# A change to a kernel

A Trainium2 kernel in raw Bass. Each change is traced through the code before it is run; then its result is given, and at the end why.

## The inputs

The reference program's inputs, by name, type and shape:

~~~text
x: float32 [32, 128, 128]
ctx_1024: float32 [32, 128, 128]
mask_1_bf0: bool [1]
mask_BxS2_fk0: float32 [32, 128]
L0_xattn_Wq: float32 [128, 128]
L0_xattn_Wk: float32 [128, 128]
L0_xattn_Wv: float32 [128, 128]
L0_xattn_Wo: float32 [128, 128]
L0_ffn_g1: float32 [128]
L0_ffn_be1: float32 [128]
L0_ffn_mix_w: float32 [128, 128]
L0_ffn_mix_b: float32 [128]
L0_ffn_g2: float32 [128]
L0_ffn_be2: float32 [128]
L0_ffn_router_w: float32 [128, 8]
L0_ffn_w1: float32 [8, 128, 512]
L0_ffn_b1: float32 [8, 512]
L0_ffn_w2: float32 [8, 512, 128]
L0_ffn_b2: float32 [8, 128]
L1_xattn_Wq: float32 [128, 128]
L1_xattn_Wk: float32 [128, 128]
L1_xattn_Wv: float32 [128, 128]
L1_xattn_Wo: float32 [128, 128]
L1_ffn_w1: float32 [512, 128]
L1_ffn_b1: float32 [512]
L1_ffn_w2: float32 [128, 512]
L1_ffn_b2: float32 [128]
L2_xattn_Wq: float32 [128, 128]
L2_xattn_bq: float32 [128]
L2_xattn_Wk: float32 [8, 128]
L2_xattn_bk: float32 [8]
L2_xattn_Wv: float32 [8, 128]
L2_xattn_bv: float32 [8]
L2_xattn_Wo: float32 [128, 128]
L2_xattn_bo: float32 [128]
L2_ffn_m1: float32 [128, 64]
L2_ffn_m2: float32 [64, 8, 64]
L2_ffn_mb: float32 [8, 64]
L2_ffn_w1: float32 [128, 8, 64]
L2_ffn_w2: float32 [64, 8, 128]
L2_ffn_b2: float32 [128]
L3_xattn_w_input: float32 [1, 128]
L3_xattn_dot_scale: float32 [128]
L3_ffn_Wg: float32 [8, 128]
L3_ffn_W1: float32 [8, 128, 512]
L3_ffn_W2: float32 [8, 256, 128]
~~~

## The kernel

This version passes the check below. Parts that the changes do not touch are left out, as marked.

~~~python
import concourse.bass as bass
from concourse import mybir
from contextlib import ExitStack
F32 = mybir.dt.float32
F32R = mybir.dt.float32r
BF16 = mybir.dt.bfloat16
F16 = mybir.dt.float16
FP8 = mybir.dt.float8e4
U32 = mybir.dt.uint32
ALU = mybir.AluOpType
ACT = mybir.ActivationFunctionType
AX = mybir.AxisListType
NB = 32
S = 128
D = 128
TOK = NB * S
GB = 4
GT = GB * S
HALF = GT // 2
NG = NB // GB
NH = 16
DH = D // NH
HQ = NH // 4
COMBO = 9 * DH
VW = 32
# ... lines 26 to 29 left out
class Steps:
    def __init__(self, eng, sem):
        self.eng, self.sem, self.base, self.n = eng, sem, 0, 0
    def start(self, base):
        self.base, self.n = base, 0
    def did(self, ins):
        ins.then_inc(self.sem, 1)
        self.n += 1
    def wait(self):
        self.eng.wait_ge(self.sem, self.base + self.n)
    def link(self, ins):
        self.did(ins)
        self.wait()
# ... lines 43 to 47 left out
    nc.clear_and_free_semaphores(sems)
    nc.all_engine_barrier()
# ... lines 50 to 56 stand in the diff
    else:
        K1, X, Q1, V = range(4)
# ... lines 59 to 65 left out
    dve_steps = 2 * (GB * 2 + GB + (2 if rope else 0) + (GB if shared_kv else 0))
    CREDIT = 2
    ctx = ExitStack()
    with ctx:
        def sb(what, shape, dt):
            return ctx.enter_context(nc.sbuf_tensor(f"{name}_{what}", shape, dt))
        def pb(what, dt=F32):
            return ctx.enter_context(nc.psum_tensor(f"{name}_{what}", [128, 2048 // mybir.dt.size(dt)], dt))
        sems = []
# ... lines 75 to 84 stand in the diff
        rot_f = sb("rot_f", [D, GT], F32) if rope else None
        k_parts = sb("k_parts", [kd, 3, GT], BF16)
# ... lines 87 to 89 left out
        mv = sb("mv", [S, GB, 2], F32)
        rstd = sb("rstd", [S, GB], F32)
# ... lines 92 to 99 stand in the diff
        out_nT = sb("out_nT", [D, S], F32)
        s_bank = [pb(f"s_bank{i}") for i in range(2)]
# ... lines 102 to 105 left out
        wo_bank16 = wo_bank[:, :].bitcast(BF16)
        prep_bank = pb("prep_bank")
# ... lines 108 to 110 left out
        mt_ready = sem("mt_ready")
        mt_copied = sem("mt_copied")
# ... lines 113 to 130 left out
        q_split = sem("q_split")
        kw_done = sem("kw_done")
# ... lines 133 to 143 stand in the diff
            return not isinstance(g, int) or g < NG
        def has_scores(b):
            return not isinstance(b, int) or b < NB
        block = ctx.enter_context(nc.Block())
        @block.sync
        def _(sp):
            def load_ctx(g, p, at):
                if not (isinstance(g, int) and g < 2):
                    sp.wait_ge(prep_ready, U * (g - 1))
                sp.dma_start(ctxT[p][:, :], core.ctxT_dram[:, bass.ds(at * GT, GT)]).then_inc(ctx_loaded[p], 16)
            def store(g, p, parts, dram, split, written, again):
                sp.wait_ge(split, g + 1)
                for half in range(2):
                    to = dram[p][half].rearrange("i r t -> r i t")
                    now = parts[:, :, half * HALF:(half + 1) * HALF]
                    sp.dma_start(to[:, 0:3, :], now).then_inc(written, 16)
                    if again:
                        sp.dma_start(to[:, 3:5, :], now[:, 0:2, :]).then_inc(written, 16)
            def stack_half(g, p, half):
# ... lines 163 to 177 stand in the diff
                store(g, g % 2, k_parts, core.k_scratch[kd], k_split, kw_done, False)
                store(g, g % 2, q_parts, core.q_scratch, q_split, qw_done, True)
                for half in range(2):
# ... lines 181 to 187 stand in the diff
                prep(g)
                if pieces:
# ... lines 190 to 193 left out
        def split_rest(eng, own, src, parts, rows, g, use, lead, done):
# ... lines 195 to 197 left out
            own.link(eng.tensor_tensor(split_r[0:rows, :], src[:, :], parts[:, 0, :], ALU.subtract))
            core.settle(eng)
            own.link(eng.tensor_copy(parts[:, 1, :], split_r[0:rows, :]))
            core.settle(eng)
            eng.tensor_tensor(parts[:, 2, :], split_r[0:rows, :], parts[:, 1, :], ALU.subtract).then_inc(done, 1)
            eng.wait_ge(done, g + 1)
            core.settle(eng)
        def values(eng, g, p):
            eng.wait_ge(prep_ready, U * g + V + 1)
            if isinstance(g, int) and g == 0:
                eng.wait_ge(fill_done, 2)
# ... lines 209 to 215 stand in the diff
                                        shared_kv[2][:, None, :].to_broadcast([S, GB, DH]), ALU.add)
            else:
                ins = eng.copy(dst, src)
            ins.then_inc(prep_free, 1)
        def may_overwrite(eng, g, split, written, copies):
            if not (isinstance(g, int) and g == 0):
                eng.wait_ge(split, g)
                eng.wait_ge(written, 32 * copies * g)
                core.settle(eng)
        @block.gpsimd
        def _(pool):
            own = Steps(pool, pool_own)
            def fill():
                for t in v_pad:
                    own.did(pool.memset(t[:, :, :, :], 0.0))
                own.wait()
                for t in v_pad:
                    pool.memset(t[:, :, :, DH:DH + 1], 1.0).then_inc(fill_done, 1)
            def late_rows(begin, end):
                if late:
                    for i in range(begin, end):
                        for k in range(2):
                            pool.indirect_dma_start(
                                out=late.rows[:, i, k, :], out_offset=None, in_=late.results[:, :],
                                in_offset=bass.IndirectOffsetOnAxis(late.index[:, k, late.first + i:late.first + i + 1], 0))\
# ... lines 241 to 258 left out
            split_rest(pool, own, k_f, k_parts, kd, 1, KL, k_lead, k_split)
            late_rows(6, 7)
            split_rest(pool, own, q_f, q_parts, D, 1, QL, q_lead, q_split)
            if late:
                for g in range(2):
# ... lines 264 to 266 left out
                    split_rest(pool, own, k_f, k_parts, kd, g + 2, KL, k_lead, k_split)
# ... lines 268 to 271 left out
            with pool.Fori(first_round, last_round) as it:
                for gg in range(2):
                    own.start(first + ((it - first_round) * 2 + gg) * steps)
                    inverse_deviation(it * 2 + gg + 2)
                    split_rest(pool, own, k_f, k_parts, kd, it * 2 + gg + 2, KL, k_lead, k_split)
# ... lines 277 to 279 left out
        def _(act):
            scale = float(DH) ** -0.5
            def take_x(g):
                act.wait_ge(prep_ready, U * g + X + 1)
# ... lines 284 to 292 stand in the diff
                    act.wait_ge(pv_done, b + CREDIT - 1)
                act.activation(probsT[n % 2][:, c * HQ:(c + 1) * HQ, :], st_bank[c % 2][:, :].rearrange(
                    "k (a q) -> k a q", a=HQ), ACT.Exp, scale=scale).then_inc(exp_done, 1)
            def copy_out(b):
                act.wait_ge(t1_ready, START + b + 1)
                act.wait_ge(wo_ready, START + b)
                act.copy(out_nT[:, :], t_bank[:, 0:S]).then_inc(ot1_copied, 1)
            def copy_outT(b):
                act.wait_ge(pv_done, b + CREDIT)
                act.wait_ge(t4_ready, START + b)
                act.copy(outT[:, :, :].rearrange("p a q -> p (a q)"), pv_bank[:, :]).then_inc(ot_copied, 1)
            def take_projection(g, use, dst, parts, rows, bias, split, written, copies, lead):
                act.wait_ge(prep_ready, U * g + use + 1)
                core.settle(act)
                may_overwrite(act, g, split, written, copies)
                for to, done in ((dst[:, :], lead), (parts[:, 0, :], prep_free)):
                    if shared_kv:
                        ins = act.activation(to, prep_bank[0:rows, :], ACT.Identity, bias=bias)
                    else:
                        ins = act.copy(to, prep_bank[0:rows, :])
                    ins.then_inc(done, 1)
            def take(use, g, p):
                if use == X:
                    take_x(g)
                elif use == V and not shared_kv:
                    values(act, g, p)
                elif not rope and use == K1:
                    take_projection(g, K1, k_f, k_parts, kd, shared_kv and shared_kv[1], k_split, kw_done, 1, k_lead)
                elif not rope and use == Q1:
                    take_projection(g, Q1, q_f, q_parts, D, shared_kv and shared_kv[0], q_split, qw_done, 2, q_lead)
            act.sem_inc(exp_done, CREDIT)
            act.sem_inc(ot1_copied, START)
# ... lines 325 to 331 stand in the diff
                    def place(j):
                        for use, g in uses_at(2 * (n % GB) + j, it * 2 + n // GB):
# ... lines 334 to 336 left out
                    exps(b, n, 0)
                    exps(b, n, 1)
# ... lines 339 to 347 stand in the diff
            entries(last_round)
            copy_outT(NB)
            copy_out(NB)
# ... lines 351 to 358 stand in the diff
                own.wait()
                core.settle(dve)
# ... lines 361 to 363 left out
            def normalise(g, at):
                dve.wait_ge(rstd_done, g + 1)
                dve.wait_ge(stats_done, g + 1)
                if not (isinstance(g, int) and g == 0):
                    dve.wait_ge(prep_ready, U * (g - 1) + X + 1)
                for j in range(GB):
                    last = dve.tensor_scalar(xn[:, j, :], core.x_tile(at * GB + j), mv[:, j, 0:1],
                                             rstd[:, j:j + 1], ALU.subtract, ALU.mult)
                last.then_inc(xn_done, 1)
            def rotate(g, use, dst, parts, split, written, copies, lead):
                first = use in (K1, Q1)
                table, into = (core.rope_cos, dst) if first else (core.rope_sin, rot_f)
                dve.wait_ge(prep_ready, U * g + use + 1)
                if first:
                    may_overwrite(dve, g, split, written, copies)
                dve.tensor_tensor(into[:, :].rearrange("p (b t) -> p b t", b=GB),
                                  prep_bank[:, :].rearrange("p (b t) -> p b t", b=GB),
                                  table[:, None, :].to_broadcast([D, GB, S]), ALU.mult).then_inc(prep_free, 1)
                if not first:
                    dve.wait_ge(prep_free, U * g + use + 1)
                    own.link(dve.tensor_tensor(dst[:, :], dst[:, :], rot_f[:, :], ALU.add))
                    dve.tensor_copy(parts[:, 0, :], dst[:, :]).then_inc(lead, 1)
                    dve.wait_ge(lead, g + 1)
            def prep(use, g, p):
                if use == V and shared_kv:
                    values(dve, g, p)
                elif rope and use in (K1, K2):
                    rotate(g, use, k_f, k_parts, k_split, kw_done, 1, k_lead)
                elif rope and use in (Q1, Q2):
                    rotate(g, use, q_f, q_parts, q_split, qw_done, 2, q_lead)
            def row_max(b, c):
                dve.wait_ge(s_ready, 4 * b + c + 1)
                dve.tensor_reduce(neg_max[:, c * HQ:(c + 1) * HQ], s_bank[c % 2][:, :].rearrange(
                    "q (a k) -> q a k", a=HQ), AX.X, ALU.max, negate=True).then_inc(max_done, 1)
            def split_max(b):
# ... lines 399 to 406 stand in the diff
                dve.wait_ge(t4_ready, START + b + 1)
                dve.wait_ge(t1_ready, START + b)
                out = t_bank[:, :].rearrange("q (c a v) -> q c a v", a=HQ, c=4)
                sums = rsum[:, :].rearrange("q (c a) -> q c a", c=4)
                own.link(dve.reciprocal(sums, out[:, :, :, DH]))
                dve.tensor_tensor(out_n[:, :].rearrange("q (c a d) -> q c a d", c=4, a=HQ), out[:, :, :, 0:DH],
                                  sums[:, :, :, None].to_broadcast([S, 4, HQ, DH]), ALU.mult).then_inc(o_norm, 1)
            def add_bias(b):
                if shared_kv:
                    own.did(dve.tensor_tensor(core.x_tile(b - 1), core.x_tile(b - 1), shared_kv[3], ALU.add))
            def add_x(b):
                if shared_kv:
                    own.wait()
# ... lines 420 to 422 left out
            for g in range(2):
                statistics(g)
                normalise(g, g)
                for use in range(U - g):
                    prep(use, g, g)
                    if use == KL and g == 0:
                        split_rest(dve, own, k_f, k_parts, kd, g, KL, k_lead, k_split)
# ... lines 430 to 435 left out
            def late_result(i):
                dve.wait_ge(late_fetched[i], 32)
                x = core.x_tile(late.first + i)
                for k in range(2):
                    own.link(dve.scalar_tensor_tensor(x, late.rows[:, i, k, :], late.gates[:, k, late.first + i:late.first + i + 1],
                                                      x, ALU.mult, ALU.add))
            def entries(it):
                for n in range(2 * GB):
# ... lines 444 to 454 left out
                    if has_scores(b + 2):
# ... lines 456 to 460 left out
                    if has_scores(b + 2):
# ... lines 462 to 464 left out
                    if has_scores(b + 2):
                        split_max(b + 2)
                    place(1)
                    if late and isinstance(it, int) and it == 0:
# ... lines 469 to 483 left out
        def _(pe):
            def scores(b, n, c):
                slot, at = n // 2 % 4, (n % 2) * S
                if c == 0 and n % 2 == 0:
                    rounds = 1 + n // (2 * GB) + scores.it
                    pe.wait_ge(stack_loaded[slot], STACKED * rounds)
                if not (isinstance(b, int) and b == 0 and c < 2):
# ... lines 491 to 510 stand in the diff
                if c == 0:
                    pe.wait_ge(ot_copied, b + 1)
                p = n // GB % 2
# ... lines 514 to 527 stand in the diff
                for a in range(HQ):
                    last = pe.transpose(t_bank[:, a * S:(a + 1) * S], outT[:, a, :], core.ident[:, :])
# ... lines 530 to 533 left out
            def project_out(b):
                pe.wait_ge(ot1_copied, START + b + 1)
# ... lines 536 to 542 stand in the diff
                    pe.wait_ge(prep_free, U * g + use)
                if use == K1:
                    pe.wait_ge(ctx_loaded[p], 16 * rounds)
                if use in (K1, K2) and use is not None:
                    w = wk[0] if use == K1 else wk[1]
                    ins = pe.matmul(prep_bank[0:kd, :], w, ctxT[p][:, :], start=True, stop=True)
                elif use == X:
                    pe.wait_ge(xn_done, g + 1)
                    for j in range(GB):
                        ins = pe.transpose(prep_bank[:, j * S:(j + 1) * S], xn[:, j, :], core.ident[:, :])
                elif use == V:
                    for j in range(GB):
                        ins = pe.matmul(prep_bank[:, j * D:(j + 1) * D], ctxT[p][:, j * S:(j + 1) * S], wv,
                                        start=True, stop=True)
                else:
                    w = wq[0] if use == Q1 else wq[1]
                    ins = pe.matmul(prep_bank[:, :], w, xnT[:, :], start=True, stop=True)
# ... lines 560 to 566 left out
            for c in range(4):
                scores(0, 0, c)
            for c in range(4):
                scores(1, 1, c)
            transpose_max(0)
            def entries(it):
                for n in range(2 * GB):
                    b = it * (2 * GB) + n
                    scores.it = it
                    def place(j):
# ... lines 577 to 580 left out
                    def ahead(c):
                        if has_scores(b + 2):
# ... lines 583 to 590 left out
                    if has_scores(b + 1):
# ... lines 592 to 594 left out
                    probs_v(b, n, 1)
                    transpose_out(b)
# ... lines 597 to 605 stand in the diff
            transpose_outT(NB)
            transpose_out(NB)
            project_out(NB)
    end_stage(nc, sems)
class Norm:
    def __init__(self, core, sb, sem, own, per_group=1):
        self.core, self.own, self.per = core, own, per_group
# ... lines 613 to 617 left out
    def statistics(self, dve, tiles):
        for j in range(GB):
            self.own.did(dve.bn_stats(self.stats[:, j, :], tiles[j]))
        self.own.wait()
# ... lines 622 to 631 left out
    def apply(self, dve, k, tiles, outs):
        dve.wait_ge(self.rstd_done, k + 1)
        dve.wait_ge(self.stats_done, k + 1)
        for j in range(GB):
            last = dve.tensor_scalar(outs[j], tiles[j], self.mv[:, j, 0:1], self.rstd[:, j:j + 1],
                                     ALU.subtract, ALU.mult)
        return last
def names(nc, ctx, name):
    def sb(what, shape, dt=F32):
        return ctx.enter_context(nc.sbuf_tensor(f"{name}_{what}", shape, dt))
    def pb(what, dt=F32):
        return ctx.enter_context(nc.psum_tensor(f"{name}_{what}", [128, 2048 // mybir.dt.size(dt)], dt))
    def sem(what):
        sem.all.append(nc.alloc_semaphore(name=f"{name}_{what}"))
        return sem.all[-1]
    sem.all = []
    return sb, pb, sem
def first(g):
    return isinstance(g, int) and g == 0
def quantised_ffn(nc, core, name, w1T, b1, wq, bq):
    FC = 4
    ctx = ExitStack()
    with ctx:
        sb, pb, sem = names(nc, ctx, name)
# ... lines 656 to 672 left out
        block = ctx.enter_context(nc.Block())
# ... lines 674 to 704 left out
        def _(act):
            def copy_xT(g, p):
# ... lines 707 to 709 left out
                act.copy(xnT[p][:, :], t_bank[:, :]).then_inc(t_copied, 1)
# ... lines 711 to 756 left out
def chosen_unit_ffn(nc, core, name, m1, m2b, w1, w2, b2, to_clear):
# ... lines 758 to 760 left out
    ctx = ExitStack()
    with ctx:
        sb, pb, sem = names(nc, ctx, name)
# ... lines 764 to 771 left out
        zeros = sb("zeros", [128, 2 * D])
# ... lines 773 to 799 left out
        block = ctx.enter_context(nc.Block())
        blocks = lambda t: t[:, :].rearrange("t (b w) -> t b w", b=BL)
        @block.sync
        def _(sp):
            sp.wait_ge(zeroed, 1)
            for first, last in CAPACITY_PARTS:
                part = to_clear[first * 8 * 8 * S:last * 8 * 8 * S, :].rearrange("(e n) d -> e n d", e=8)
                sp.dma_start(part[:, 0:2 * S, :].rearrange("e (p j) d -> p e (j d)", j=2),
                             zeros[:, None, :].to_broadcast([S, 8, 2 * D])).then_inc(cleared, 16)
            sp.wait_ge(cleared, 16 * len(CAPACITY_PARTS))
        @block.gpsimd
        def _(pool):
            own = Steps(pool, pool_own)
            pool.memset(zeros[:, :], 0.0).then_inc(zeroed, 1)
# ... lines 814 to 874 left out
        def _(act):
            def copy_xT(g, p):
# ... lines 877 to 879 left out
                act.copy(xnT[p][:, :], t_bank[:, :]).then_inc(t_copied, 1)
            def copy_lr(g, p):
# ... lines 882 to 884 left out
                act.copy(lrT[p][0:LR, :], t_bank[0:LR, :]).then_inc(lr_copied, 1)
            def copy_tops(b):
# ... lines 887 to 889 left out
                act.copy(topsT[:, :], o_bank16[:, 0:FC * S]).then_inc(oT_copied, 1)
# ... lines 891 to 978 left out
def one_head_attention(nc, core, name, w_in, dot_scale):
    ctx = ExitStack()
    with ctx:
        sb, pb, sem = names(nc, ctx, name)
# ... lines 983 to 991 left out
        neg_max = [sb(f"neg_max{i}", [S, GB]) for i in range(2)]
# ... lines 993 to 995 left out
        probsT = sb("probsT", [S, GT])
# ... lines 997 to 1012 left out
        block = ctx.enter_context(nc.Block())
        @block.sync
        def _(sp):
            def load(p, at):
                sp.dma_start(ctxT[p][:, :], core.ctxT_dram[:, bass.ds(at * GT, GT)]).then_inc(loaded[p], 16)
                sp.dma_start(mask[p][:, :], core.mask_dram[bass.ds(at, 1), :].to_broadcast([S, GT])).then_inc(loaded[p], 16)
# ... lines 1019 to 1041 left out
        def _(dve):
# ... lines 1043 to 1051 left out
            def masked(g, p, rounds):
# ... lines 1053 to 1059 left out
                dve.tensor_reduce(neg_max[p][:, :], att[p][:, :, :], AX.X, ALU.max, negate=True).then_inc(max_done, 1)
# ... lines 1061 to 1082 left out
        def _(act):
            def copy_xT(g):
# ... lines 1085 to 1087 left out
                act.copy(xnT[:, :], t_bank[:, :]).then_inc(t_copied, 1)
# ... lines 1089 to 1103 left out
            with act.Fori(0, NG // 2) as it:
                for p in range(2):
# ... lines 1106 to 1108 left out
                    act.copy(probsT[:, :], p_bank[:, :]).then_inc(p_copied, 1)
# ... lines 1110 to 1112 left out
        def _(pe):
# ... lines 1114 to 1120 left out
            def logits(g, p, rounds):
# ... lines 1122 to 1125 left out
                for j in range(GB):
                    dst = a_bank[:, j * S:(j + 1) * S]
# ... lines 1128 to 1156 left out
def routed_ffn(nc, core, name, w1, w1_loaded, w2_dram, b1, router_w, norms, mix_w, mix_b_dram, b2_dram, slots_in, slots_out, late):
# ... lines 1158 to 1163 left out
    UT = 256
# ... lines 1165 to 1175 left out
    HB = 3
# ... lines 1177 to 1181 left out
    ctx = ExitStack()
    with ctx:
        sb, pb, sem = names(nc, ctx, name)
        w2 = sb("w2", [128, NE * FC * D])
        b2 = sb("b2", [S, NE * D])
        zeros = sb("zeros", [S, 2 * D])
# ... lines 1188 to 1213 left out
        pick = sb("pick", [S, 2, NB, NE])
# ... lines 1215 to 1219 left out
        slot = sb("slot", [S, 2, NB])
# ... lines 1221 to 1290 left out
        block = ctx.enter_context(nc.Block())
        chunk = lambda c: slice(c * RT, (c + 1) * RT)
        def begun_beside(u, ahead, before=1):
# ... lines 1294 to 1297 left out
        half = lambda g: slice(g % 2 * GB, (g % 2 + 1) * GB)
        @block.sync
        def _(sp):
# ... lines 1301 to 1319 left out
            for p, (first, last) in enumerate(PARTS):
                region = slots_in[first * NE * REGION:last * NE * REGION, :].rearrange("(e n) d -> e n d", e=NE)
                sp.dma_start(region[:, 0:UT, :].rearrange("e (p j) d -> p e (j d)", j=2),
                             zeros[:, None, :].to_broadcast([S, NE, 2 * D])).then_inc(cleared, 16)
# ... lines 1324 to 1337 left out
        def _(pool):
# ... lines 1339 to 1378 left out
            pool.memset(zeros[:, :], 0.0).then_inc(zeroed, 1)
# ... lines 1380 to 1396 left out
        def _(dve):
            own = Steps(dve, dve_own)
            over_e = lambda v: v[:, :, None].to_broadcast([S, RT, NE])
            def statistics(g):
                for b in range(g * GB, (g + 1) * GB):
                    own.did(dve.bn_stats(stats_x[:, b, :], core.x_tile(b)))
                own.wait()
# ... lines 1404 to 1412 left out
            def mix(g):
# ... lines 1414 to 1416 left out
                for j in range(GB):
# ... lines 1418 to 1421 left out
                    if j == GB - 1:
                        own.wait()
                dve.sem_inc(z_added, 1)
            def statistics_1(g):
                own.wait()
                for i in range(g % 2 * GB, (g % 2 + 1) * GB):
                    own.did(dve.bn_stats(stats_1[:, i, :], x1[:, i, :]))
                own.wait()
# ... lines 1430 to 1441 left out
            def below_max(c):
# ... lines 1443 to 1445 left out
                dve.tensor_tensor(lg[:, :, :], logits, over_e(lmax[:, :]), ALU.subtract).then_inc(l_done, 1)
# ... lines 1447 to 1466 left out
            def locate(c):
# ... lines 1468 to 1477 left out
                dve.tensor_copy(index[:, :, chunk(c)], slot[:, :, chunk(c)]).then_inc(index_done, 1)
# ... lines 1479 to 1514 left out
            def out_rows(c):
# ... lines 1516 to 1519 left out
                own.wait()
# ... lines 1521 to 1528 left out
            def copy_w1(u):
# ... lines 1530 to 1533 left out
                dve.tensor_copy(w1_u[u % 2][:, :], w1[:, bass.ds(e * (FC * 128), FC * 128)]).then_inc(w1_copied, 1)
# ... lines 1535 to 1700 left out
        def _(pe):
# ... lines 1702 to 1752 left out
            def hidden(u):
                pe.wait_ge(x_copied, u + 1)
                pe.wait_ge(w1_copied, u + 1)
                for q in range(2):
                    if 2 * u + q >= HB:
                        pe.wait_ge(a_done, 2 * u + q - HB + 1)
                    for f in range(2 * q, 2 * q + 2):
                        dst = h_bank[(2 * u + q) % HB][:, f % 2 * UT:(f % 2 + 1) * UT]
# ... lines 1761 to 1822 left out
def capacity_ffn(nc, core, name, w1, w1_loaded, w2_dram, router_w, capacity, slots_in, slots_out, out):
# ... lines 1824 to 1828 left out
    UT = 256
# ... lines 1830 to 1843 left out
    ctx = ExitStack()
    with ctx:
        sb, pb, sem = names(nc, ctx, name)
# ... lines 1847 to 1856 left out
        pick = sb("pick", [S, 2, NB, NE])
# ... lines 1858 to 1865 left out
        slot = sb("slot", [S, 2, NB])
# ... lines 1867 to 1933 left out
        block = ctx.enter_context(nc.Block())
# ... lines 1935 to 2006 left out
        def _(dve):
# ... lines 2008 to 2010 left out
            def statistics(c):
                for b in range(c * RT, (c + 1) * RT):
                    own.did(dve.bn_stats(stats[:, b, :], core.x_tile(b)))
                own.wait()
# ... lines 2015 to 2025 left out
            def choose(c):
# ... lines 2027 to 2030 left out
                for k, left in enumerate((logits, rest_l[:, :, :])):
                    picked = pick[:, k, chunk(c), :]
# ... lines 2033 to 2043 left out
                dve.tensor_tensor(diff[c % 2][:, :], top[:, 1, :], top[:, 0, :], ALU.subtract).then_inc(diff_done, 1)
            def locate(c):
# ... lines 2046 to 2057 left out
                own.wait()
# ... lines 2059 to 2071 left out
            def table(p):
# ... lines 2073 to 2080 left out
                own.wait()
# ... lines 2082 to 2110 left out
            def out_rows(c):
# ... lines 2112 to 2116 left out
                own.wait()
# ... lines 2118 to 2127 left out
            def copy_w1(u):
# ... lines 2129 to 2132 left out
                dve.tensor_copy(w1_u[u % 2][:, :], w1[:, bass.ds(e * (2 * FC * 128), 2 * FC * 128)]).then_inc(w1_copied, 1)
# ... lines 2134 to 2155 left out
            own.wait()
# ... lines 2157 to 2195 left out
        def _(act):
            def copy_xn(g):
# ... lines 2198 to 2200 left out
                act.copy(xnT[g % 2][:, :], t_bank[g % 2][:, :]).then_inc(t_copied, 1)
# ... lines 2202 to 2208 left out
            def copy_x(u):
# ... lines 2210 to 2212 left out
                act.copy(xT[u % 3][:, :], t_bank[u % 2][:, 0:UT]).then_inc(x_copied, 1)
# ... lines 2214 to 2236 left out
        def _(pe):
# ... lines 2238 to 2244 left out
            def logits(g):
                c, half = g // 2, g % 2
# ... lines 2247 to 2292 left out
            def result(u):
# ... lines 2294 to 2299 left out
                for j in range(2):
                    for f in range(FC):
                        last = pe.matmul(y_bank[:, j * D:(j + 1) * D], h[p][:, f, j * S:(j + 1) * S],
                                         w2[:, bass.ds(e * (FC * D) + f * D, D)], start=(f == 0), stop=(f == FC - 1))
# ... lines 2304 to 2318 left out
def program(nc, ap, out, stages=range(8)):
    core = Core()
    ctx = ExitStack()
    with ctx:
        def sb(what, shape, dt=F32):
            return ctx.enter_context(nc.sbuf_tensor(what, shape, dt))
        def dram(what, shape, dt):
            return nc.dram_tensor(what, shape, dt, kind="Internal").ap()
        x_sb = sb("x_sb", [S, (1 + NB + GB) * D])
        x_all = x_sb[:, D:(1 + NB) * D].rearrange("t (b d) -> t b d", d=D)
        core.x_tile = lambda b: x_sb[:, bass.ds((b + 1) * D, D)]
        core.wrapped = lambda g: g % NG
        core.x_group = lambda g: x_sb[:, bass.ds(g * GT + D, GT)]
        settled = ctx.enter_context(nc.semaphore("settled"))
        core.settle = lambda eng: eng.sem_inc(settled, 1)
        core.ctxT_dram, core.ctx_dram, core.mask_dram = ap["ctxT"], ap["ctx"], ap["mask"]
        core.q_scratch = [dram(f"q_scratch{i}", (2, 5, D, HALF), BF16) for i in range(2)]
        core.k_scratch = {n: [dram(f"k_scratch{n}_{i}", (2, 3, n, HALF), BF16) for i in range(2)] for n in (D, DH)}
        routed_in = dram("routed_in", (8 * TOK, D), F32)
        routed_out = [dram(f"routed_out{i}", (tiles * 256 + 7 * 256, D), F32) for i, tiles in enumerate((16, 16))]
        slots_in = dram("slots_in", (8 * TOK, D), F32)
        slots_out = [dram(f"slots_out{i}", ((last - first) * 8 * 256 + 7 * 256, D), F32)
# ... lines 2341 to 2347 stand in the diff
        core.ones_row = sb("ones_row", [1, S])
        core.iota8 = sb("iota8", [S, 8])
        core.iota_units = sb("iota_units", [S, 64])
        core.earlier = sb("earlier", [S, S], BF16)
        wide_earlier = sb("wide_earlier", [S, S])
        core.ones16 = sb("ones16", [S, S], BF16)
        core.first_tie = sb("first_tie", [128, 128], BF16)
# ... lines 2355 to 2361 left out
        def weight(what, shape):
            t = sb(f"w_{what}", shape)
            loads.append((t[tuple([slice(None)] * len(shape))], ap[what], f"w_{what}"))
            return t[tuple([slice(None)] * len(shape))]
        def spread(what, n, dt=F32):
            t = sb(f"w_{what}", [128, n], dt)
            loads.append((t[:, :], ap[what].to_broadcast([128, n]), f"w_{what}"))
# ... lines 2369 to 2374 left out
        att["L2", "k"] = weight("L2_wk", [D, DH])
        att["L2", "v"] = weight("L2_wv", [D, D])
        att["L2", "o"] = weight("L2_wo", [D, D])
        bq, bk = weight("L2_bq", [D, 1]), weight("L2_bk", [DH, 1])
        bv, bo = spread("L2_bv", DH), spread("L2_bo", D)
# ... lines 2380 to 2392 left out
        exp_w1 = early.enter_context(nc.sbuf_tensor("exp_w1", [D, 8 * 512], F32))[:, :]
        x_loaded = ctx.enter_context(nc.semaphore("x_loaded"))
        exp_w1_loaded = ctx.enter_context(nc.semaphore("exp_w1_loaded"))
        exp3_w1_loaded = ctx.enter_context(nc.semaphore("exp3_w1_loaded"))
        first_loaded = ctx.enter_context(nc.semaphore("first_loaded"))
        rest_loaded = ctx.enter_context(nc.semaphore("rest_loaded"))
        quantised = ctx.enter_context(nc.semaphore("quantised"))
        needed_first = ("ident", "w_L0_wq", "w_L0_wk", "w_L0_wv", "w_L0_wo")
        first_loads = [load for load in loads if load[2] in needed_first]
        rest_loads = [load for load in loads if load[2] not in needed_first]
        def load_rest(sp):
            for dst, src, _ in rest_loads:
                sp.dma_start(dst, src).then_inc(rest_loaded, 16)
        def load_last_expert(sp, e):
            at = bass.ds(e * 512, 512)
            sp.dma_start(exp3_w1[:, at], ap["L3_exp_w1"].rearrange("d e f -> d (e f)")[:, at]).then_inc(exp3_w1_loaded, 16)
# ... lines 2409 to 2416 stand in the diff
                    sp.dma_start(dst, src).then_inc(first_loaded, 16)
                sp.dma_start(x_all, ap["x"].rearrange("b t d -> t b d")).then_inc(x_loaded, 16)
                if 0 not in stages:
# ... lines 2420 to 2426 stand in the diff
                pool.memset(x_sb[:, (1 + NB) * D:], 0.0)
                pool.memset(core.minus_half[:, :], -0.5)
                pool.memset(core.ones_row[:, :], 1.0)
            @block.vector
            def _(dve):
# ... lines 2432 to 2438 stand in the diff
                def _(dve):
                    dve.wait_ge(rest_loaded, 16 * len(rest_loads))
# ... lines 2441 to 2455 left out
        late.rows, late.gates, late.index = (late_ctx.enter_context(nc.sbuf_tensor(f"late_{what}", shape, dt)) for what, shape, dt in (
            ("rows", [S, 16, 2, D], F32), ("gates", [S, 2, NB], F32), ("index", [S, 2, NB], U32)))
# ... lines 2458 to 2468 left out
        if 4 in stages:
            multi_head_attention(nc, core, "A2", [att["L2", "q"]], [att["L2", "k"]], att["L2", "v"], att["L2", "o"],
                                 shared_kv=(bq, bk, bv, bo), pieces=load_last_expert)
# ... lines 2472 to 2476 left out
            capacity_ffn(nc, core, "E3", exp3_w1, exp3_w1_loaded, ap["L3_exp_w2"], moe3_router, CAPACITY,
                         slots_in, slots_out, out)
# ... lines 2479 to 2489 stand in the diff
    same = np.kron(np.eye(2, dtype=np.float32), np.ones((64, 64), np.float32))
    c["first_tie"] = (np.eye(128, dtype=np.float32) - np.triu(same, 1)).astype(np.float32)
    half = 4
    inv_freq = (1.0 / np.float32(10000.0) ** (np.arange(0, 8, 2, dtype=np.float32) / np.float32(8))).astype(np.float32)
    angle = np.outer(np.arange(128, dtype=np.float32), inv_freq).astype(np.float32)
    cos, sin = np.cos(angle), np.sin(angle)
    d = np.arange(128) // 16
    c["rope_cos"] = np.ascontiguousarray(cos[:, d % half].T).astype(np.float32)
    c["rope_sin"] = np.ascontiguousarray((sin[:, d % half] * np.where(d < half, -1.0, 1.0)).T).astype(np.float32)
# ... lines 2499 to 2557 left out
~~~

## The check

Each version is built for the chip and then run in the instruction-level simulator with its race detector on. The run must end, and the outputs must be finite and agree with the reference within bounds. A version can fail by a data race, a semaphore race, a deadlock, NaN or inf, wrong values, a read of memory that it has not written, or a refusal by the build. The simulator fills memory that was never written with NaN and refuses most reads of bytes that still belong to an earlier tile.

## Change 1, to the kernel above

~~~diff
--- before.py
+++ after.py
@@ -50,7 +50,8 @@
 def multi_head_attention(nc, core, name, wq, wk, wv, wo, rope=False, shared_kv=None,
                          load_rest=None, pieces=None, late=None):
     kd = DH if shared_kv else D
-    kheads = 1 if shared_kv else NH
+    vheads = 1 if shared_kv else NH
+    MAX_ROWS = slice(S - 2 * NH, S)
     if rope:
         K1, K2, X, Q1, Q2, V = range(6)
         PLACE = {V: 0, K1: 1, K2: 2, X: 3, Q1: 4, Q2: 5}
@@ -75,10 +76,10 @@
         def sem(what):
             sems.append(nc.alloc_semaphore(name=f"{name}_{what}"))
             return sems[-1]
-        q_stack = [sb(f"q_stack{i}", [COMBO, NH, HALF], BF16) for i in range(4)]
-        k_stack = [sb(f"k_stack{i}", [COMBO, kheads, HALF], BF16) for i in range(4)]
+        q_stack = [sb(f"q_stack{i}", [S, NH, HALF], BF16) for i in range(4)]
+        k_stack = [sb(f"k_stack{i}", [S, NH, HALF], BF16) for i in range(4)]
         ctxT = [sb(f"ctxT{i}", [D, GT], F32) for i in range(2)]
-        v_pad = [sb(f"v_pad{i}", [S, GB, kheads, VW], F32) for i in range(2)]
+        v_pad = [sb(f"v_pad{i}", [S, GB, vheads, VW], F32) for i in range(2)]
         probsT = [sb(f"probsT{i}", [S, NH, S], F32) for i in range(2)]
         k_f = sb("k_f", [kd, GT], F32)
         q_f = sb("q_f", [D, GT], F32)
@@ -92,8 +93,8 @@
         xn = sb("xn", [S, GB, D], F32)
         xnT = sb("xnT", [D, GT], F32)
         neg_max = sb("neg_max", [S, NH], F32)
-        max_parts = sb("max_parts", [S, 2 * NH], BF16)
-        max_partsT = [sb(f"max_partsT{i}", [2 * NH, S], BF16) for i in range(2)]
+        max_parts = sb("max_parts", [S, S], BF16)
+        hi, lo = MAX_ROWS.start, MAX_ROWS.start + NH
         outT = sb("outT", [128, HQ, S], F32)
         rsum = sb("rsum", [S, NH], F32)
         out_n = sb("out_n", [S, D], F32)
@@ -133,11 +134,12 @@
         qw_done = sem("qw_done")
         ctx_loaded = [sem(f"ctx_loaded{i}") for i in range(2)]
         stack_loaded = [sem(f"stack_loaded{i}") for i in range(4)]
+        constant_rows = sem("constant_rows")
         dve_own = sem("dve_own")
         pool_own = sem("pool_own")
         fill_done = sem("fill_done")
         late_fetched = [sem(f"late_fetched{i}") for i in range(16)] if late else None
-        STACKED = 16 * 2
+        STACKED = 16 * (4 if shared_kv else 2)
         last_round = NG // 2 - 1
         first_round = 1 if late else 0
         def exists(g):
@@ -163,15 +165,27 @@
                 slot = 2 * p + half
                 if not (isinstance(g, int) and g < 2):
                     sp.wait_ge(pv_done, CREDIT + GB * g - 6 + 2 * half)
-                for dest, dram, heads, step, written in ((k_stack[slot], core.k_scratch[kd], kheads, 0, kw_done),
-                                                         (q_stack[slot], core.q_scratch, NH, 1, qw_done)):
+                for dest, dram, shared, step, written in ((k_stack[slot], core.k_scratch[kd], shared_kv, 0, kw_done),
+                                                          (q_stack[slot], core.q_scratch, None, 1, qw_done)):
                     core.settle(sp)
                     sp.wait_ge(written, 32 * (1 + step) * (g + 1))
-                    rows = dram[p][half].rearrange("i (d h) t -> (i d) (h t)", h=heads)
-                    span = rows.shape[1]
-                    three = bass.AP(tensor=rows.tensor, offset=rows.offset,
-                                    ap=[[span, 3 * DH], [step * DH * span, 3], [1, span]])
-                    sp.dma_start(dest[:, :, :].rearrange("r h t -> r (h t)"), three).then_inc(stack_loaded[slot], 16)
+                    if shared:
+                        rows = dram[p][half].rearrange("i d t -> (i d) t")
+                        span = rows.shape[1]
+                        each = bass.AP(tensor=rows.tensor, offset=rows.offset, ap=[[span, 3 * DH], [0, NH], [1, span]])
+                        for i in range(3):
+                            sp.dma_start(dest[i:COMBO:3, :, :], each).then_inc(stack_loaded[slot], 16)
+                    else:
+                        rows = dram[p][half].rearrange("i (d h) t -> (i d) (h t)", h=NH)
+                        span = rows.shape[1]
+                        three = bass.AP(tensor=rows.tensor, offset=rows.offset,
+                                        ap=[[span, 3 * DH], [step * DH * span, 3], [1, span]])
+                        sp.dma_start(dest[0:COMBO, :, :].rearrange("r h t -> r (h t)"), three)\
+                            .then_inc(stack_loaded[slot], 16)
+            def constants(slot):
+                flat = lambda t: t.rearrange("r h t -> r (h t)")
+                sp.dma_start(flat(k_stack[slot][COMBO:S, :, :]), core.pick_dram).then_inc(constant_rows, 16)
+                sp.dma_start(flat(q_stack[slot][COMBO:hi, :, :]), core.pick_dram[0:hi - COMBO, :]).then_inc(constant_rows, 16)
             def prep(g):
                 if g + 1 < NG:
                     load_ctx(g + 1, (g + 1) % 2, g + 1)
@@ -181,7 +195,11 @@
                     stack_half(g, g % 2, half)
             load_ctx(0, 0, 0)
             prep(0)
+            constants(0)
+            constants(1)
             prep(1)
+            constants(2)
+            constants(3)
             if load_rest:
                 load_rest(sp)
             for g in range(2, NG):
@@ -209,7 +227,7 @@
             else:
                 eng.wait_ge(pv_done, CREDIT + GB * (g - 1))
             core.settle(eng)
-            src = prep_bank[:, :].rearrange("k (b h d) -> k b h d", b=GB, h=NH)[:, :, 0:kheads, :]
+            src = prep_bank[:, :].rearrange("k (b h d) -> k b h d", b=GB, h=NH)[:, :, 0:vheads, :]
             dst = v_pad[p][:, :, :, 0:DH]
             if shared_kv:
                 ins = eng.tensor_tensor(dst[:, :, 0, :], src[:, :, 0, :],
@@ -284,9 +302,12 @@
                 if not (isinstance(g, int) and g == 0):
                     act.wait_ge(prep_ready, U * (g - 1) + QL + 1)
                 act.copy(xnT[:, :], prep_bank[:, :]).then_inc(prep_free, 1)
-            def copy_max(b, q):
-                act.wait_ge(mt_ready, b + 1)
-                act.copy(max_partsT[q][:, :], wo_bank16[0:2 * NH, 0:S]).then_inc(mt_copied, 1)
+            def spread_max(b, n, half):
+                if half == 0:
+                    act.wait_ge(mt_ready, b + 1)
+                heads, at = slice(half * NH // 2, (half + 1) * NH // 2), n % 2 * S
+                act.copy(q_stack[n // 2 % 4][MAX_ROWS, heads, at:at + S],
+                         wo_bank16[MAX_ROWS, None, 0:S].to_broadcast([2 * NH, NH // 2, S])).then_inc(mt_copied, 1)
             def exps(b, n, c):
                 act.wait_ge(st_ready, 4 * b + c + 1)
                 if c == 0:
@@ -325,7 +346,8 @@
             for g in range(2):
                 for use in range(U - g):
                     take(use, g, g)
-            copy_max(0, 0)
+            for half in range(2):
+                spread_max(0, 0, half)
             def entries(it):
                 for n in range(2 * GB):
                     b = it * (2 * GB) + n
@@ -339,9 +361,11 @@
                     place(0)
                     exps(b, n, 2)
                     if has_scores(b + 1):
-                        copy_max(b + 1, (n + 1) % 2)
+                        spread_max(b + 1, n + 1, 0)
                     copy_out(b)
                     exps(b, n, 3)
+                    if has_scores(b + 1):
+                        spread_max(b + 1, n + 1, 1)
                     place(1)
             with act.Fori(0, last_round) as it:
                 entries(it)
@@ -351,8 +375,10 @@
         @block.vector
         def _(dve):
             own = Steps(dve, dve_own)
+            own.did(dve.memset(max_parts[:, :], 0.0))
             dve.sem_inc(x_added, START)
             dve.memset(pv_bank[:, :], 1.0).then_inc(pv_done, CREDIT)
+            own.wait()
             def statistics(at):
                 for j in range(GB):
                     own.did(dve.bn_stats(stats[:, j, :], core.x_tile(at * GB + j)))
@@ -399,8 +425,8 @@
                 dve.wait_ge(max_done, 4 * (b + 1))
                 if not (isinstance(b, int) and b == 0):
                     dve.wait_ge(mt_ready, b)
-                own.link(dve.tensor_copy(max_parts[:, 0:NH], neg_max[:, :]))
-                dve.tensor_tensor(max_parts[:, NH:2 * NH], neg_max[:, :], max_parts[:, 0:NH], ALU.subtract)\
+                own.link(dve.tensor_copy(max_parts[:, hi:lo], neg_max[:, :]))
+                dve.tensor_tensor(max_parts[:, lo:S], neg_max[:, :], max_parts[:, hi:lo], ALU.subtract)\
                     .then_inc(m_split, 1)
                 dve.wait_ge(m_split, b + 1)
             def divide(b):
@@ -491,20 +517,21 @@
                     pe.wait_ge(max_done, 4 * b + c - 1)
                 for a in range(HQ):
                     h = c * HQ + a
-                    last = pe.matmul(s_bank[c % 2][:, a * S:(a + 1) * S], q_stack[slot][:, h, at:at + S],
-                                     k_stack[slot][:, h % kheads, at:at + S], start=True, stop=True)
+                    last = pe.matmul(s_bank[c % 2][:, a * S:(a + 1) * S], q_stack[slot][0:COMBO, h, at:at + S],
+                                     k_stack[slot][0:COMBO, h, at:at + S], start=True, stop=True)
                 last.then_inc(s_ready, 1)
             def scoresT(b, n, c):
                 pe.wait_ge(exp_done, 4 * b + c - 1 + CREDIT)
-                if c == 0:
-                    pe.wait_ge(mt_copied, b + 1)
+                if c == 0 and isinstance(b, int) and b == 0:
+                    pe.wait_ge(constant_rows, 4 * 2 * 16)
+                if c % 2 == 0:
+                    pe.wait_ge(mt_copied, 2 * b + c // 2 + 1)
                 slot, at = n // 2 % 4, (n % 2) * S
                 for a in range(HQ):
                     h = c * HQ + a
                     dst = st_bank[c % 2][:, a * S:(a + 1) * S]
-                    pe.matmul(dst, k_stack[slot][:, h % kheads, at:at + S], q_stack[slot][:, h, at:at + S],
-                              start=True, stop=False)
-                    last = pe.matmul(dst, core.pick_head[:, h, :], max_partsT[n % 2][:, :], start=False, stop=True)
+                    last = pe.matmul(dst, k_stack[slot][:, h, at:at + S], q_stack[slot][:, h, at:at + S],
+                                     start=True, stop=True)
                 last.then_inc(st_ready, 1)
             def probs_v(b, n, c):
                 pe.wait_ge(exp_done, 4 * b + c + 1 + CREDIT)
@@ -514,14 +541,14 @@
                 for a in range(HQ):
                     h = c * HQ + a
                     last = pe.matmul(pv_bank[a * VW:(a + 1) * VW, c * S:(c + 1) * S],
-                                     v_pad[p][:, n % GB, h % kheads, :], probsT[n % 2][:, h, :], start=True, stop=True)
+                                     v_pad[p][:, n % GB, h % vheads, :], probsT[n % 2][:, h, :], start=True, stop=True)
                 if c == 3:
                     last.then_inc(pv_done, 1)
             def transpose_max(b):
                 pe.wait_ge(m_split, b + 1)
                 if not (isinstance(b, int) and b == 0):
                     pe.wait_ge(x_added, START + b - 1)
-                pe.transpose(wo_bank16[0:2 * NH, 0:S], max_parts[:, :], core.ident16[:, :]).then_inc(mt_ready, 1)
+                pe.transpose(wo_bank16[:, 0:S], max_parts[:, :], core.ident16[:, :]).then_inc(mt_ready, 1)
             def transpose_outT(b):
                 pe.wait_ge(ot_copied, b + 1)
                 pe.wait_ge(ot1_copied, START + b)
@@ -536,7 +563,7 @@
                 if isinstance(b, int) and b >= NB - 1:
                     pe.wait_ge(x_added, START + b)
                 else:
-                    pe.wait_ge(mt_copied, b + 2)
+                    pe.wait_ge(mt_copied, 2 * b + 4)
                 pe.matmul(wo_bank[:, 0:D], out_nT[:, :], wo, start=True, stop=True).then_inc(wo_ready, 1)
             def prep(g, p, rounds, use):
                 if not (isinstance(g, int) and U * g + use == 0):
@@ -597,9 +624,9 @@
                     scoresT(b, n, 3)
                     ahead(3)
                     place(1)
-                    project_out(b)
                     probs_v(b, n, 2)
                     probs_v(b, n, 3)
+                    project_out(b)
             with pe.Fori(0, last_round) as it:
                 entries(it)
             entries(last_round)
@@ -2341,7 +2368,7 @@
                      for i, (first, last) in enumerate(CAPACITY_PARTS)]
         core.ident = sb("ident", [128, 128])
         core.ident16 = sb("ident16", [128, 128], BF16)
-        core.pick_head = sb("pick_head", [2 * NH, NH, S], BF16)
+        core.pick_dram = dram("pick_rows", (S - COMBO, NH * HALF), BF16)
         core.rope_cos = sb("rope_cos", [D, S])
         core.rope_sin = sb("rope_sin", [D, S])
         core.minus_half = sb("minus_half", [128, 2 * GB])
@@ -2409,8 +2436,11 @@
         def load_expert(sp, e):
             at = bass.ds(e * 512, 512)
             sp.dma_start(exp_w1[:, at], ap["L0_exp_w1"].rearrange("d e f -> d (e f)")[:, at]).then_inc(exp_w1_loaded, 16)
-        with nc.sbuf_tensor("wide_pick", [2 * NH, NH, S], F32) as wide_pick, nc.Block() as block:
-            first_loads.append((wide_pick[:, :, :], ap["pick_head"], "wide_pick"))
+        picked = ctx.enter_context(nc.semaphore("picked"))
+        pick_stored = ctx.enter_context(nc.semaphore("pick_stored"))
+        with nc.sbuf_tensor("narrow_pick", [S - COMBO, NH], F32) as narrow_pick,\
+                nc.sbuf_tensor("wide_pick", [S - COMBO, NH, HALF], BF16) as wide_pick, nc.Block() as block:
+            first_loads.append((narrow_pick[:, :], ap["pick_rows"], "narrow_pick"))
             @block.sync
             def _(sp):
                 for dst, src, _ in first_loads:
@@ -2420,7 +2450,10 @@
                     load_rest(sp)
                     for e in range(8):
                         load_expert(sp, e)
+                sp.wait_ge(picked, 1)
+                sp.dma_start(core.pick_dram, wide_pick[:, :, :].rearrange("r h t -> r (h t)")).then_inc(pick_stored, 16)
                 sp.wait_ge(x_loaded, 16)
+                sp.wait_ge(pick_stored, 16)
             @block.gpsimd
             def _(pool):
                 pool.memset(x_sb[:, 0:D], 0.0)
@@ -2432,7 +2465,8 @@
                 dve.memset(core.ones16[:, :], 1.0)
                 dve.wait_ge(first_loaded, 16 * len(first_loads))
                 dve.tensor_copy(core.ident16[:, :], core.ident[:, :])
-                dve.tensor_copy(core.pick_head[:, :, :], wide_pick[:, :, :])
+                dve.tensor_copy(wide_pick[:, :, :], narrow_pick[:, :, None].to_broadcast([S - COMBO, NH, HALF]))\
+                    .then_inc(picked, 1)
         def convert_rest():
             with nc.Block() as block:
                 @block.vector
@@ -2479,11 +2513,10 @@
 def shape_constants():
     import numpy as np
     c = {"ident": np.eye(128, dtype=np.float32)}
-    pick = np.zeros((32, 16, 128), np.float32)
+    pick = np.zeros((56, 16), np.float32)
     for part in range(2):
-        for h in range(16):
-            pick[16 * part + h, h, :] = 1.0
-    c["pick_head"] = pick
+        pick[24 + 16 * part:40 + 16 * part, :] = np.eye(16, dtype=np.float32)
+    c["pick_rows"] = pick
     c["iota8"] = np.arange(8, dtype=np.float32).reshape(1, 8)
     c["iota_units"] = np.arange(64, dtype=np.float32).reshape(1, 64)
     c["earlier"] = np.triu(np.ones((128, 128), np.float32), 1)
~~~

### Trace

**1. Hunks in order.**
- Head: `kheads` becomes `vheads`, and `MAX_ROWS = slice(96, 128)`.
- Buffers: both stacks become [128, 16, 256] BF16. `max_parts` becomes [128, 128], `max_partsT` goes, and `hi, lo` = 96, 112.
- Semaphores: `constant_rows` is new. `STACKED` is 64 when shared, else 32.
- SP: a shared k stack is filled by three strided DMAs. `constants(slot)` fills rows 72 and up.
- `values`: `vheads`.
- ACT: `spread_max`, two halves, replaces `copy_max`.
- DVE: a memset of `max_parts`, and new columns in `split_max`.
- PE: `scores` uses 72 rows. `scoresT` uses one 128-row matmul. The `mt_copied` counts double, the transpose is full size, and `project_out` moves after `probs_v(b, n, 3)`.
- Program: `pick_dram`, `narrow_pick`, `wide_pick`, `picked`, `pick_stored`, and a `pick_rows` constant of shape 56x16.

**2. Algebra of the new contraction.** `pick[24+16*part : 40+16*part] = eye(16)` covers constant rows 24..39 and 40..55, which are stack rows 96..111 and 112..127. `k_stack[96+j, h, :]` is therefore 1 only for j = h, and the same holds at 112+j. Rows 72..95 are zero in k. In q they come from `pick_dram[0:24]`, also zero. Rows 96..127 of q hold transposed `max_parts` columns 96..127: the high parts, then the low parts, copied across heads. The matmul for head h adds hi[h, q] + lo[h, q] to the 72-row sum, which is the old pair of matmuls. `scores` reads only `0:COMBO`, so no maximum enters it.

**3. Shared k rows.** The old pattern put source row x at destination rows 3x, 3x+1 and 3x+2 with step 0. The new `dest[i:COMBO:3]` takes rows i, i+3, ..., 24 of them, from `each` = [[256,24],[0,16],[1,256]]. The row mapping is the same, now repeated over 16 heads. The partition step is in dim 0 of the destination, as the Trainium skill on DMA asks. No destination element is named twice. There are three k loads and one q load, giving 64 = `STACKED`. Non-shared has two loads, 32.

**4. Who writes the constants first?** SP loads `narrow_pick` as part of `first_loads`. DVE waits for all of these, then copies [56,16] broadcast to [56,16,256] and increments `picked`. SP waits `picked` 1, stores 56x4096 elements, and waits `pick_stored` 16 before its block ends. Attention reads `pick_dram` in later blocks. The shapes agree: 16*256 = 4096 on both sides.

**5. Can `scoresT` read unwritten rows?** Eight DMAs add 16 each to `constant_rows`. PE waits 4*2*16 = 128 at b = 0, c = 0. That is the full total, so shared counting cannot mislead it. Later batches follow on PE. Stack reloads touch only rows 0..71, so the constants persist. ACT rewrites q rows 96..127, disjoint from q constants 72..95.

**6. Does waiting for all four slots hang?** `constants(2)` and `constants(3)` follow `prep(1)`. That needs `prep_ready` U for `load_ctx(2)`, k and q splits of group 1, and the scratch stores. PE, ACT and DVE make group 1's uses except the last, V, in their prologues: `for use in range(U - g)`. Pool's group 1 splits are also outside the loop. None needs `scoresT(0)`. The wait closes.

**7. `spread_max` operands.** The source is `wo_bank16[96:128, None, 0:128]` broadcast to [32, 8, 128]. The destination is q rows 96..127, heads 0..7 or 8..15, columns `n%2*128`. ScalarE may read BF16 in PSUM at its element alignment, by the PSUM page. For n = 7 the call passes 8: slot 0, column 0, correct for the next round's batch. Batch 1 gives slot 0, column 128; batch 5 gives slot 2, column 128.

**8. Counts.** Batch b finishes its halves at 2b+1 and 2b+2. `scoresT` waits 2b+1 at c = 0 (heads 0..7 are c = 0, 1) and 2b+2 at c = 2. For b = 0 these are 1 and 2; for b = 13, 27 and 28; for b = 31, 63 and 64. `project_out(b)` waits 2b+4, both halves of b+1. For b = 31 it waits on `x_added` instead, and `project_out(30)` already waited 64.

**9. Overwrite of q maximum rows.** `spread_max(b)` overwrites what `scoresT(b-8)` read. It waits `mt_ready` for `transpose_max(b)`, later in PE order, and matmuls complete in program order. Rows 0..71 of slot 0 are reloaded for g = 2 after `pv_done` 2+8-6 = 4, both old batches finished.

**10. `wo_bank` in the first trip.** For b ≥ 1, `transpose_max(b+1)` follows `project_out(b-1)`, which waited 2b+2. In entry 0 no such projection exists, and `scoresT(0, 0, 0)` waits only for half 0. Can `transpose_max(1)` overwrite while half 1 reads? A PE wait on a later ACT result would order it: `scoresT(…, 2)` waits `mt_copied` 2, `probs_v(…, 0)` needs `exp_done` 3, and `transpose_outT(0)` needs `ot_copied` 1, whose copy follows half 1 on ACT. The order in lines 583 to 594 is left out. Any one of the three before the transpose closes it, but this is not closed on printed lines.

**11. Moved `project_out`, cycle search.** PE now needs exps(b, 3) before projecting. Those need `copy_out(b)`, which needs `transpose_out(b)` (earlier on PE) and `wo_ready` START+b, projection b-1. That projection needs the spread of b, in ACT's previous entry. Half 1 of b+1 comes after exps 3 and needs nothing from `project_out(b)`. `transpose_max(b+1)` needs `x_added` START+b, from projection b-1. On DVE, waiting for projection b cannot block exps(b, 3), whose scores are already issued. No cycle is found.

**12. DVE memset.** `own.did(...memset(max_parts))` is followed by `own.wait()`, so later column writes and the transpose are ordered behind it. It adds one to the prologue's own count. The loop base is in left-out lines, and `dve_steps` counts only loop work. `split_max(b)` still waits `mt_ready` b before rewriting. Columns 0..95 stay zero, so the transpose meets no NaN. Its BF16 output is 128 unit-step elements, whole words.

**13. Space.** Non-shared stages keep their stack bytes and lose 4096 B of `pick_head` and 512 B of `max_partsT`, for 192 B more in `max_parts`. The shared stage gains 4*7680 = 30720 B but has `v_pad` of 1024 B, against 16384 B for non-shared. Apart from resident weights it is about 15 KiB below the other stages, which also hold 16 KiB extras. The full total cannot be formed. `wide_pick` stays 8192 B.

**14. Weighing.** No printed line fails. The remaining risks are the hidden PE order in entry 0 (a race), the hidden DVE base count, and space in the shared stage. The riskiest new access is the 128-row read of both stacks in `scoresT`, closed by `pe.wait_ge(constant_rows, 4 * 2 * 16)` with the two `mt_copied` waits. The forecast is that the version passes.

Verdict before the run: it passes the check (chance of passing: 80 in 100).

### Result

The version failed with a data race.

~~~text
RaceCondition: Single-core race (core 0)
READ(A0_q_stack0) without proper synchronization with prior op WRITE(A0_q_stack0) that updates A0_constant_rows to 32, but this READ only waited on A0_constant_rows >= 0. The prior op is SDMA packets on HWDGE queue of SP (qSPDynamicHW) engines 0,1,2,3,4,5,6,7,8,9,10,11 (#20 on engine 0).
Prior Instruction I-115 :  SP DMACopy out=[dt.bfloat16@A0_q_stack0_set+294912:[[4096, 24], [1, 4096]]] in=[dt.bfloat16@pick_rows_set:[[4096, 24], [1, 4096]]] queue=qSPDynamicHW mode=Copy oob_is_err=True cce_op=AluOpType.bypass single_packet=False ant_dge_precooked=True  update:S[A0_constant_rows]+=16
Current Instruction I-1823 :  PE Matmult wait:S[A0_mt_copied]>=R[PE_tmp_1820] out=[dt.float32@A0_st_bank0_set:[[512, 128], [1, 128]]] in=[dt.bfloat16@A0_q_stack0_set:[[4096, 128], [1, 128]], dt.bfloat16@A0_k_stack0_set:[[4096, 128], [1, 128]]] start_tensor_calc=True stop_tensor_calc=True tile_size=(128, 128) tile_position=(0, 0) 
~~~

## Trying a fix

The message sets the second constant DMA, q_stack0 from element 294912 = 72 * 4096 (row 72), count 32, against a PE matmul over all 128 rows that waited on constant_rows for nothing. `scoresT` emits `constant_rows, 4 * 2 * 16` only if `isinstance(b, int) and b == 0`. PE runs `pe.Fori(0, last_round)`, where b = it * 8 + n is symbolic, then `entries(last_round)`, where b runs from 24. The condition is never true, so change 1's wait is never issued for any slot. A repair can put a wait for the full 128 before the first 128-row read. Testing n, an int in every entry, gives it once a round at n = 0, exactly where the change meant it. The other printed int tests guarding new waits or rows show no such slip.

~~~diff
--- before.py
+++ after.py
@@ -523,5 +523,5 @@
             def scoresT(b, n, c):
                 pe.wait_ge(exp_done, 4 * b + c - 1 + CREDIT)
-                if c == 0 and isinstance(b, int) and b == 0:
+                if c == 0 and n == 0:
                     pe.wait_ge(constant_rows, 4 * 2 * 16)
                 if c % 2 == 0:
~~~

Entry n = 0 of the first round now waits for all eight DMAs, 8 * 16 = 128, before any full-height read, and later entries follow it on PE. The count stays at 128, so later rounds pass at once. Constants of slots 2 and 3 need only group 1's scratch work, so no cycle appears. What remains is likely ordering of `wo_bank` in entry 0, the hidden DVE base count and the space of the shared stage. Chance of passing: 85 in 100.

The patched version passed the check.

The run confirms that no race is left at these reads and that the wait on all four slots closes; the patched version was not run on a chip. The patch cures the fault. It gives up nothing of the change, though the waits of later rounds are already met. The forecast does not name the wait in `load_ctx(2, …)` for `prep_ready` U, but group 1's projections wait for a higher count of the same semaphore, so it brings no further need. The calls of `scoresT` for c = 0 stand in left-out lines, so that the new wait comes before the first full-height read rests on the passing run. No other place to mend shows in print.

## Why change 1 failed

A Python test on a loop index is decided while the kernel is built, and a wait that it skips then has no instruction. This comes from the code. The `stack_loaded` waits cover separate DMAs. Before the change the head selector was an SBUF tensor written in an earlier block, so attention had no constant DMA to wait for.

A chip is exposed too: the Trainium skill on DMA says that only the full completion count shows that the data has landed. The constants of slots 0 and 1 are issued before `prep(1)`, so a bad read of them may be rare (not run).

The trace in hindsight. Step 5 went wrong: "PE waits 4*2*16 = 128 at b = 0, c = 0." It took the guard as a test made at run time. The printed prologue calls only `scores` and `transpose_max(0)`, never `scoresT`. Reading `with pe.Fori(0, last_round) as it:` and `entries(last_round)`, where b starts at 24, beside `b = it * (2 * GB) + n` would have shown that no traced `b` is the integer 0. The same `isinstance` form is mostly used elsewhere to skip a wait, where a false test adds the wait; here it was meant to add one. In `values` it also adds one, `eng.wait_ge(fill_done, 2)`, and that works because the prologue, `for g in range(2)`, passes the integer 0.

Step 6 then tested a wait that did not exist for deadlock; the patched version has that wait, and its run ended. Step 14 named the wait as the closing line, and its "No printed line fails" is false for the same reason. Step 10's suspicion about `wo_bank` rests on an order that the patched version leaves alone. It drew no report in that run, though no printed line shows the order. Step 13's "16 KiB extras" was not shown to belong to the stages compared.

To carry over. When a change adds a one-time wait under an `isinstance(b, int)` guard, list every call that traces the function and check that one passes the integer. Where the index inside `Fori` is a register, as here, such a wait is never emitted.
